# A change to a kernel

A Trainium2 kernel in raw Bass. Each change is traced through the code before it is run; then its result is given, and at the end why.

## The inputs

From the reference program:

~~~python
kernel_name = 'mk_xattn_ffn_d1_seqx_r8_0a059a'
~~~

The reference program's inputs, by name, type and shape:

~~~text
x: float32 [4, 256, 256]
ctx_1024: float32 [4, 256, 128]
L0_xattn_in_proj_w: float32 [256, 128]
L0_xattn_conv_w: float32 [256, 4]
L0_xattn_conv_b: float32 [256]
L0_xattn_x_proj_w: float32 [40, 256]
L0_xattn_dt_proj_w: float32 [256, 8]
L0_xattn_dt_proj_b: float32 [256]
L0_xattn_A_log: float32 [256, 16]
L0_xattn_D: float32 [256]
L0_ffn_Wg: float32 [256, 8]
L0_ffn_w1: float32 [8, 256, 1024]
L0_ffn_w2: float32 [8, 1024, 256]
~~~

## The kernel

This version passes the check below. Parts that the changes do not touch are left out, as marked.

~~~python
from contextlib import ExitStack
import numpy as np
import concourse.bass as bass
from concourse import mybir
F32 = mybir.dt.float32
F32R = mybir.dt.float32r
BF16 = mybir.dt.bfloat16
U32 = mybir.dt.uint32
ALU = mybir.AluOpType
ACT = mybir.ActivationFunctionType
AX = mybir.AxisListType
P = 128
B, L, DM = 4, 256, 256
DC = 128
DI, DS, TAPS, DR = 256, 16, 4, 8
EC = DI // P
T = B * L
TILES = T // P
BT = L // P
NE, TOPK, DFF = 8, 2, 1024
CAP = (5 * T * TOPK // NE + 3) // 4
SLOTS = NE * CAP
ET = (CAP + P - 1) // P
EROWS = [min(P, CAP - t * P) for t in range(ET)]
FC = DFF // P
KC = DM // P
ROW = DM + 2
DROPPED = 8192.0
EPS = 1e-5
CB, DSK, CONVW, ALOG = 0, 1, 2, 2 + TAPS
DTB = ALOG + DS
NCH = DTB + 1
CID, CTRI, CDST = 0, P, 2 * P
CIOTA = CDST + TILES
CBASE = CIOTA + NE
CEND = CBASE + BT * NE
NCONST = CEND + BT * NE
BC = 2 * DS
XPC = 2 * BC
WP = 4
FP = FC // WP
PAIRS = DS // 2
STEPS = B * PAIRS
DRING = 4
CASTS = 2
HRING = 3
SUMS = 2
SLOTS_DA = 2
W1_LATER = 4
EXP_SET = "natural_log_exp_and_others"
YBANK, CBANK, BBANK, WBANK, DABANK = 0, 1, 2, 3, 4
V0BANK = DABANK + 2
XBANK = [CBANK] + [BBANK] * (B - 1)
TOPAT = 2 * BT * NE
FAR = 8192.0
def c_bank(g):
    return WBANK if g == STEPS - 1 else CBANK
def cols(b):
    return slice(b * L, (b + 1) * L)
def tiles_range(b):
    return range(b * BT, (b + 1) * BT)
def tiles_of(b):
    return slice(b * BT, (b + 1) * BT)
def build(nc, x, ctx_t, inproj_t, xproj_t, dt_small, conv_w, chan, wg, w1, w2, consts, slot_numbers, sel,
          out):
    xe_dram = nc.dram_tensor("expert_rows", [SLOTS, ROW], F32, kind="Internal").ap()
    b_dram = nc.dram_tensor("b_rows", [B, DS, L], F32, kind="Internal").ap()
    with ExitStack() as ctx:
        def alloc(stack, name, shape, dt=F32):
            return stack.enter_context(nc.sbuf_tensor(name, shape, dt))
        def sb(name, shape, dt=F32):
            return alloc(ctx, name, shape, dt)
# ... lines 73 to 85 left out
        onesf = sb("onesf", [P, P])
        fill = sb("fill", [P, ROW])
        nhalf = sb("nhalf", [P, TILES])
        stats = sb("stats", [P, TILES, 6])
# ... lines 90 to 119 left out
        def sm(name, shape, dt=F32):
            return alloc(scan_mem, name, shape, dt)
# ... lines 122 to 154 left out
        ps = ctx.enter_context(nc.psum_tensor("ps", [P, 8, 2 * L], F32))
        y = ps[:, YBANK, :].rearrange("p (t e) -> p t e", e=DI)
        def by_chunk(bank):
            return ps[:, bank, :].rearrange("p (c t) -> p c t", c=EC)
        def decays(r):
            return ps[:, DABANK + 2 * r:DABANK + 2 * r + 2, :]
        s = {n: ctx.enter_context(nc.semaphore(n)) for n in (
            "ones_made ctx_in0 ctx_in inp_in dts_in xps_in x_in0 x_in small_in sel_in sel_done w1_in w2_in xe_in fill_made xe_filled "
            "cw_in ch_in cw_done a_done const_done xe0_psum wdt_psum wdt_done cv_step cv_done conv_psum u_done "
            "xp_psum hi_done brow_done brow_out b_lo_in b_hi_in stack_done v_psum "
# ... lines 165 to 173 left out
        def _(sp):
# ... lines 175 to 183 left out
            def spread_b(b):
                sp.wait_ge(s["brow_done"], b + 1)
                sp.dma_start(b_dram[b], brow[0:DS, :]).then_inc(s["brow_out"], 16)
                sp.wait_ge(s["brow_out"], 16 * (b + 1))
                if b >= 2:
                    sp.wait_ge(s["dbu_done"], PAIRS * (b - 1) - 1)
                for name, n0, n1 in (("b_lo_in", 0 if b else 2 * CASTS, PAIRS), ("b_hi_in", PAIRS, DS)):
                    sp.dma_start(bsb[b % 2][:, n0:n1, :], b_dram[b:b + 1, n0:n1, :].to_broadcast([P, n1 - n0, L])
                                 ).then_inc(s[name], 16)
            def x1_to_out(b):
                sp.wait_ge(s["x1_done"], b + 1)
                sp.dma_start(out[cols(b)].rearrange("(t p) d -> p t d", p=P), x1[:, tiles_of(b), :]
                             ).then_inc(s["x1_out"], 16)
            spread_b(0)
            sp.wait_ge(s["fill_made"], 1)
            sp.dma_start(xe_dram.rearrange("(t p) r -> p t r", p=P),
                         fill[:, None, :].to_broadcast([P, SLOTS // P, ROW])).then_inc(s["xe_filled"], 16)
            spread_b(1)
            spread_b(2)
# ... lines 203 to 210 left out
            def rows_in(e):
                sp.dma_start(xe[:, 0:2, :], xe_dram[e * CAP:e * CAP + 2 * P].rearrange("(t p) r -> p t r", p=P)).then_inc(s["xe_in"], 16)
                sp.dma_start(xe[0:EROWS[2], 2, :], xe_dram[e * CAP + 2 * P:(e + 1) * CAP]).then_inc(s["xe_in"], 16)
# ... lines 214 to 216 left out
            def w1_load(e):
                sp.wait_ge(s["w1hi_done"], WP * e)
                sp.wait_ge(s["w1lo_done"], WP * e)
                sp.dma_start(w1raw[:], w1[e]).then_inc(s["w1_in"], 16)
# ... lines 221 to 241 left out
        def _(pool):
            nc.gpsimd.memset(onesf[:], 1.0).then_inc(s["ones_made"], 1)
            nc.gpsimd.memset(ones[:], 1.0)
            nc.gpsimd.memset(nhalf[:], -0.5)
            nc.gpsimd.memset(fill[:, 0:DM + 1], 0.0)
            nc.gpsimd.memset(fill[:, DM + 1:ROW], DROPPED).then_inc(s["fill_made"], 1)
            def z_rstd(n, tiles):
                pool.wait_ge(s["z_stats"], n)
                nc.gpsimd.tensor_scalar(vz[:, tiles], mvz[:, tiles, 1], EPS, None, ALU.add).then_inc(s["z_var"], 1)
                pool.wait_ge(s["z_var"], n)
                nc.gpsimd.tensor_tensor(rz[:, tiles], vz[:, tiles], nhalf[:, tiles], ALU.pow
                                        ).then_inc(s["z_rstd"], 1)
                pool.wait_ge(s["z_rstd"], n)
                nc.gpsimd.tensor_tensor(pmz[:, tiles], mvz[:, tiles, 0], rz[:, tiles], ALU.mult
                                        ).then_inc(s["z_mean"], 1)
                pool.wait_ge(s["z_mean"], n)
                nc.gpsimd.tensor_scalar(nmz[:, tiles], pmz[:, tiles], -1.0, None, ALU.mult
                                        ).then_inc(s["z_scale"], 1)
# ... lines 260 to 286 left out
            def softplus_d(b):
                pool.wait_ge(s["sp_exp"], b + 1)
                nc.gpsimd.tensor_scalar(spd, spe, 1.0, -1.0, ALU.add, ALU.add).then_inc(s["sp_d"], 1)
            def softplus_w(b):
                pool.wait_ge(s["sp_t"], b + 1)
                pool.wait_ge(s["sp_d"], b + 1)
                nc.gpsimd.tensor_tensor(spt, spt, spd, ALU.subtract).then_inc(s["sp_w"], 1)
            def softplus_delta(b):
                pool.wait_ge(s["sp_ln"], b + 1)
                pool.wait_ge(s["sp_w"], b + 1)
                nc.gpsimd.tensor_tensor(delta[:, :, cols(b)], spl, spt, ALU.add).then_inc(s["delta_done"], EC)
            def delta_u(b):
                pool.wait_ge(s["delta_done"], EC * (b + 1))
                nc.gpsimd.tensor_tensor(du[:, :, cols(b)], delta[:, :, cols(b)], u[:, :, cols(b)], ALU.mult
                                        ).then_inc(s["du_done"], 1)
            def add_x(b):
                pool.wait_ge(s["gate_done"], b + 1)
                nc.gpsimd.tensor_tensor(x1[:, tiles_of(b), :], x1[:, tiles_of(b), :], xnat[:, tiles_of(b), :], ALU.add
                                        ).then_inc(s["x1_done"], 1)
            def row_rstd(b):
                pool.wait_ge(s["ln_var"], b + 1)
                nc.gpsimd.tensor_scalar(vx[:, tiles_of(b)], mvx[:, tiles_of(b), 1], EPS, None, ALU.add
                                        ).then_inc(s["ln_eps"], 1)
                pool.wait_ge(s["ln_eps"], b + 1)
                nc.gpsimd.tensor_tensor(rx[:, tiles_of(b)], vx[:, tiles_of(b)], nhalf[:, tiles_of(b)], ALU.pow
                                        ).then_inc(s["ln_rstd"], 1)
            def send(j):
                b = j // BT
                pool.wait_ge(s["gates_done"], b + 1)
                pool.wait_ge(s["slots_done"], b + 1)
                pool.wait_ge(s["xn_done"], j + 1)
                for k in range(TOPK):
                    nc.gpsimd.indirect_dma_start(
                        xe_dram, bass.IndirectOffsetOnAxis(ap=sloti[:, j, k:k + 1], axis=0),
                        xrow[:, j, k, :], None, bounds_check=SLOTS - 1, oob_is_err=False
                    ).then_inc(s["scattered1" if b == B - 1 else "scattered0"], 16)
            for j in range(1, STEPS):
                b, p = divmod(j - DRING, PAIRS)
                if b >= 1 and p == 0:
                    add_x(b - 1)
                if b >= 1 and p == (1 if b == B - 1 else 2):
                    row_rstd(b - 1)
                if b >= 0 and b + 1 < B:
                    if p == 3:
                        softplus_d(b + 1)
                        softplus_w(b + 1)
                    if p == 4:
                        softplus_delta(b + 1)
                        delta_u(b + 1)
                if b == 0 and p == 5:
                    z_rstd(2, slice(BT, TILES))
                if b == 2 and p in (1, 5):
                    if p == 1:
                        pool.wait_ge(s["xe_filled"], 16)
                    send(0 if p == 1 else 1)
                if b == 3 and p in (2, 3):
                    send(p)
                drive(j)
# ... lines 345 to 355 left out
            def low_w2(e, m):
                fs = slice(m * FP, (m + 1) * FP)
                pool.wait_ge(s["w2hi_done"], WP * e + m + 1)
                nc.gpsimd.tensor_tensor(w2lo[:, fs, :], w2raw[:, fs, :], w2hi[:, fs, :].bitcast(F32),
                                        ALU.subtract).then_inc(s["w2lo_done"], 1)
            def fetch(e):
                pool.wait_ge(s["meta_done"], 2 * (e + 1))
                if e >= 1:
                    pool.wait_ge(s["res_out"], 16 * ET * e)
                for t in range(ET):
                    nc.gpsimd.indirect_dma_start(
                        so_far[0:EROWS[t], t, :], None, out,
                        bass.IndirectOffsetOnAxis(ap=dst[0:EROWS[t], e * ET + t, :], axis=0),
                        bounds_check=T - 1, oob_is_err=False).then_inc(s[f"so_far_in{t}"], 16)
            def send_results(e):
                for t in range(ET):
                    pool.wait_ge(s["r_done"], ET * e + t + 1)
                    nc.gpsimd.indirect_dma_start(
                        out, bass.IndirectOffsetOnAxis(ap=dst[0:EROWS[t], e * ET + t, :], axis=0),
                        eo[0:EROWS[t], t, :], None, bounds_check=T - 1, oob_is_err=False
                    ).then_inc(s["res_out"], 16)
            pool.wait_ge(s["xthi_done"], KC)
# ... lines 378 to 380 left out
            for e in range(NE):
                pool.wait_ge(s["w2_in"], 16 * (e + 1))
                for m in range(WP // 2 if e == NE - 1 else WP):
                    low_w2(e, m)
                    if m == WP // 2 - 1 and e >= 1:
                        send_results(e - 1)
                fetch(e)
            send_results(NE - 1)
        @block.scalar
        def _(act):
# ... lines 391 to 393 left out
            act.dma_start(cwb[:], conv_w[None, :, :].to_broadcast([P, TAPS, DI])).then_inc(s["cw_in"], 16)
            nc.scalar.preload_act_table(ACT.Silu)
            def z_silu(tiles, scaled):
                act.wait_ge(s["z_scale"], scaled)
                for j in tiles:
                    ins = nc.scalar.activation(zs[:, j, :], xnat[:, j, :], ACT.Silu,
                                               bias=nmz[:, j:j + 1], scale=rz[:, j:j + 1])
                ins.then_inc(s["zs_done"], 1)
            def u_silu(b, bank):
                act.wait_ge(s["conv_psum"], b)
                for c in range(EC):
                    nc.scalar.activation(u[:, c, cols(b)], by_chunk(bank)[:, c, :], ACT.Silu,
                                         bias=ch[:, c, CB:CB + 1]).then_inc(s["u_done"], 1)
            def hi_rows(b):
                nc.scalar.activation(stack[:, cols(b)], ps[0:XPC, XBANK[b], 0:L], ACT.Copy).then_inc(s["hi_done"], 1)
            def b_rows(b):
                act.wait_ge(s["xp_psum"], b + 1)
                if b:
                    act.wait_ge(s["brow_out"], 16 * b)
                nc.scalar.activation(brow[0:DS, :], ps[0:DS, XBANK[b], 0:L], ACT.Copy).then_inc(s["brow_done"], 1)
            def decay_exps(b, bank):
                act.wait_ge(s["v_psum"], b + 1)
                if b:
                    act.wait_ge(s["delta_done"], EC * b)
                    nc.scalar.activation(spe, by_chunk(bank), ACT.Abs).then_inc(s["sp_abs"], 1)
                else:
                    for c in range(EC):
                        nc.scalar.activation(spe[:, c, :], ps[:, bank + c, 0:L], ACT.Abs,
                                             bias=ch[:, c, DTB:DTB + 1]).then_inc(s["sp_abs"], 1)
                act.wait_ge(s["sp_abs"], EC + b)
                nc.scalar.activation(spe, spe, ACT.Exp, scale=-1.0).then_inc(s["sp_exp"], 1)
            def logs(b):
                act.wait_ge(s["sp_exp"], b + 1)
                nc.scalar.activation(spl, spe, ACT.Ln, bias=1.0).then_inc(s["sp_ln"], 1)
            def z_turned(b):
                act.wait_ge(s["zt_psum"], b + 1)
                nc.scalar.activation(zst[:, tiles_of(b), :], ps[:, WBANK, :].rearrange("p (j d) -> p j d", j=BT),
                                     ACT.Copy).then_inc(s["zt_done"], 1)
            def b_copy(j, bank):
                act.wait_ge(s["b_psum"], j + 1)
                nc.scalar.activation(bsb[0][:, 2 * j:2 * j + 2, :], by_chunk(bank), ACT.Copy
                                     ).then_inc(s["b_done"], 1)
            def decay(g):
                b, p = divmod(g, PAIRS)
                for c in range(EC):
                    if c or g < SLOTS_DA:
                        act.wait_ge(s["scan_done"], g + 1)
                    else:
                        act.wait_ge(s["half_done"], g - SLOTS_DA + 1)
                    act.wait_ge(s["delta_done"], EC * b + c + 1)
                    for i in range(2):
                        n = 2 * p + i
                        ins = nc.scalar.activation(
                            decays(g % SLOTS_DA)[:, c, i * L + 1:(i + 1) * L],
                            delta[:, c, b * L + 1:(b + 1) * L],
                            ACT.Exp, scale=anegs[:, c, n:n + 1])
                    ins.then_inc(s["da_done"], 1)
            def x1_turned(b):
                act.wait_ge(s["xt_psum"], b + 1)
                if b:
                    act.wait_ge(s["lg_psum"], b)
                nc.scalar.activation(xnt[:], by_chunk(BBANK), ACT.Copy).then_inc(s["xt_done"], 1)
            def normalise(j):
                act.wait_ge(s["ln_scale"], j // BT + 1)
                nc.scalar.activation(xrow[:, j, :, 0:DM],
                                     x1[:, j:j + 1, :].to_broadcast([P, TOPK, DM]), ACT.Identity,
                                     bias=nmx[:, j:j + 1], scale=rx[:, j:j + 1]).then_inc(s["xn_done"], 1)
            def row_scales(b):
                act.wait_ge(s["ln_rstd"], b + 1)
                nc.scalar.activation(nrx[:, tiles_of(b)], rx[:, tiles_of(b)], ACT.Copy, scale=-1.0
                                     ).then_inc(s["ln_neg"], 1)
                act.wait_ge(s["ln_neg"], b + 1)
                for j in range(b * BT, (b + 1) * BT):
                    ins = nc.scalar.activation(nmx[:, j:j + 1], mvx[:, j, 0:1], ACT.Copy, scale=nrx[:, j:j + 1])
                ins.then_inc(s["ln_scale"], 1)
            def top_exp(b):
                act.wait_ge(s["oh_done"], b + 1)
                for j in range(b * BT, (b + 1) * BT):
                    ins = nc.scalar.activation(ntop[:, j:j + 1], top[:, j, 0:1], ACT.Copy, scale=nrx[:, j:j + 1])
                ins.then_inc(s["top_bias"], 1)
                act.wait_ge(s["top_bias"], b + 1)
                for j in range(b * BT, (b + 1) * BT):
                    ins = nc.scalar.activation(etop[:, j, :], top[:, j, :], ACT.Exp, bias=ntop[:, j:j + 1],
                                               scale=rx[:, j:j + 1])
                ins.then_inc(s["top_exp"], 1)
            def split_w1(e, m):
                fs = slice(m * FP * P, (m + 1) * FP * P)
                act.wait_ge(s["w1_in"], 16 * (e + 1))
                act.wait_ge(s["h_psum"], FC * e)
                nc.scalar.activation(w1hi[:, :, fs], w1raw[:, :, fs], ACT.Copy
                                     ).then_inc(s["w1hi_done"], 1)
            act.wait_ge(s["wdt_psum"], 1)
            nc.scalar.activation(wdt[:], ps[:, YBANK, :].rearrange("p (k d) -> p k d", k=EC), ACT.Copy
                                 ).then_inc(s["wdt_done"], 1)
            act.wait_ge(s["ch_in"], 16)
            for c in range(EC):
                act.wait_ge(s["cv_done"], c + 1)
                nc.scalar.activation(u[:, c, cols(0)], conv0[:, c, :], ACT.Silu, bias=ch[:, c, CB:CB + 1]
                                     ).then_inc(s["u_done"], 1)
            nc.scalar.preload_act_table_set(EXP_SET)
            nc.scalar.activation(anegs[:], ch[:, :, ALOG:ALOG + DS], ACT.Exp).then_inc(s["a_exp"], 1)
            act.wait_ge(s["sel_in"], 16)
            nc.scalar.activation(sels[:], brow[0:XPC, 0:BC], ACT.Copy).then_inc(s["sel_done"], 1)
            decay_exps(0, V0BANK)
            logs(0)
            b_copy(0, BBANK)
            act.wait_ge(s["sel_done"], 1)
            b_rows(0)
            hi_rows(0)
            b_copy(1, WBANK)
            act.wait_ge(s["a_neg"], 1)
            decay(0)
            decay(1)
            def silu_pieces(b, bank, tiles, scaled):
                nc.scalar.preload_act_table(ACT.Silu)
                u_silu(b, bank)
                z_silu(tiles, scaled)
                nc.scalar.preload_act_table_set(EXP_SET)
            for g in range(STEPS):
                b, p = divmod(g, PAIRS)
                if g + 2 < STEPS:
                    decay(g + 2)
                nb = b + 1
                if g == 0:
                    silu_pieces(1, YBANK, range(BT), 1)
                if b == 0 and p == 6:
                    silu_pieces(2, WBANK, range(BT, 3 * BT), 2)
                if b == 1 and p == 6:
                    silu_pieces(3, WBANK, range(3 * BT, TILES), 2)
                if nb < B:
                    if p == (1 if b else 2):
                        b_rows(nb)
                        hi_rows(nb)
                    if p == 2:
                        decay_exps(nb, WBANK)
                        logs(nb)
                if b >= 1:
                    if p == (2 if b == B - 1 else 3):
                        x1_turned(b - 1)
                    if p == (3 if b == B - 1 else 5):
                        row_scales(b - 1)
                        for j in range((b - 1) * BT, b * BT):
                            normalise(j)
                    if p == (4 if b == B - 1 else 6):
                        top_exp(b - 1)
                if b == B - 1 and p in (1, 4):
                    for m in range(WP // 2):
                        split_w1(0, m + (WP // 2 if p == 4 else 0))
                if p == (7, 7, 6, 2)[b]:
                    z_turned(b)
            x1_turned(B - 1)
            row_scales(B - 1)
            for j in range((B - 1) * BT, TILES):
                normalise(j)
            top_exp(B - 1)
            def split_w2(e, m):
                fs = slice(m * FP, (m + 1) * FP)
                act.wait_ge(s["w2_in"], 16 * (e + 1))
                act.wait_ge(s["o_psum"], e)
                nc.scalar.activation(w2hi[:, fs, :], w2raw[:, fs, :], ACT.Copy).then_inc(s["w2hi_done"], 1)
            def rows_hi(e):
                act.wait_ge(s["xet_psum"], e + KC)
                nc.scalar.activation(xthi[:, :, bass.ds(e * CAP, CAP)], ps[:, 6:8, 0:CAP], ACT.Copy
                                     ).then_inc(s["xthi_done"], 1)
            def hidden_hi(e, f):
                act.wait_ge(s["h_psum"], e * FC + f + 1)
                nc.scalar.activation(hthi[:, f, :], ps[:, f % 4, 0:CAP], ACT.Relu).then_inc(s["hthi_done"], 1)
            def expert(e, first, last):
                for f in range(FC):
                    hidden_hi(e, f)
                    if f < WP:
                        split_w2(e, f)
                if not last:
                    rows_hi(e + 1)
                    for m in range(WP):
                        split_w1(e + 1, m)
                if last:
                    for c in range(KC):
                        act.wait_ge(s["o_psum"], NE + c)
                        nc.scalar.activation(eot[:, c, :], ps[:, 4 + c, 0:CAP], ACT.Copy
                                             ).then_inc(s["o_done"], 1)
                else:
                    act.wait_ge(s["o_psum"], e + 1)
                    nc.scalar.activation(eot[:], ps[:, 4:6, 0:CAP], ACT.Copy).then_inc(s["o_done"], 1)
            for c in range(KC):
                act.wait_ge(s["xet_psum"], c + 1)
                nc.scalar.activation(xthi[:, c, 0:CAP], ps[:, 6 + c, 0:CAP], ACT.Copy
                                     ).then_inc(s["xthi_done"], 1)
            expert(0, True, False)
            with act.Fori(1, NE - 1) as e:
                expert(e, False, False)
            expert(NE - 1, False, True)
        @block.tensor
        def _(pe):
            pe.wait_ge(s["ones_made"], 1)
            def keep_clock(n, bank):
                for _ in range(n):
                    nc.tensor.matmul(ps[:, bank, 0:P], onesf[:], onesf[:], start=True, stop=True)
            def x_proj(b, c, bank):
                return nc.tensor.matmul(ps[0:XPC, bank, 0:L], xps[:, c, :], u[:, c, cols(b)],
                                        start=(c == 0), stop=(c == EC - 1))
            def dt_bias(bank):
                for c in range(EC):
                    nc.tensor.matmul(by_chunk(bank)[:, c, :], dts[0:1, 2 * DI + c * P:2 * DI + (c + 1) * P],
                                     onesf[0:1, 0:1].to_broadcast([1, L]), start=(c == 0), stop=False,
                                     skip_group_check=True)
            def dt_part(b, k, bank):
                for c in range(EC):
                    ins = nc.tensor.matmul(by_chunk(bank)[:, c, :], wdt[:, k, c * P:(c + 1) * P],
                                           u[:, k, cols(b)], start=False, stop=(k == EC - 1),
                                           skip_group_check=True)
                return ins
            def first_dt(k):
                for c in range(EC):
                    ins = nc.tensor.matmul(ps[:, V0BANK + c, 0:L], wdt[:, k, c * P:(c + 1) * P], u[:, k, cols(0)],
                                           start=(k == 0), stop=(k == EC - 1))
                return ins
            def conv(b, c, bank):
                acc = by_chunk(bank)[:, c, :]
                for k in range(TAPS):
                    ins = nc.tensor.matmul(acc[:, k:L], cwb[:, TAPS - 1 - k, c * P:(c + 1) * P],
                                           ctxs[:, b * L:(b + 1) * L - k], start=(c == 0 and k == 0),
                                           stop=(k == TAPS - 1), skip_group_check=True)
                if c == EC - 1:
                    ins.then_inc(s["conv_psum"], 1)
            def z_turn(b):
                for n in range(2 * BT):
                    j, c = 2 * b + n // 2, n % 2
                    ins = nc.tensor.transpose(
                        ps[:, WBANK, n * P:(n + 1) * P],
                        zs[:, 2 * b + c, (j % 2) * P:(j % 2 + 1) * P], ident)
                ins.then_inc(s["zt_psum"], 1)
            def b_cast(j, bank):
                for i in range(2):
                    n = 2 * j + i
                    for c in range(EC):
                        ins = nc.tensor.matmul(ps[:, bank, i * L:(i + 1) * L], xps[:, c, n:n + 1].to_broadcast([P, P]),
                                               u[:, c, cols(0)], start=(i == 0 and c == 0), stop=(c == EC - 1),
                                               skip_group_check=True)
                ins.then_inc(s["b_psum"], 1)
            def c_cast(g):
                b, p = divmod(g, PAIRS)
                pe.wait_ge(s["stack_done"], b + 1)
                if g == STEPS - 1:
                    pe.wait_ge(s["zt_done"], B)
                elif g:
                    pe.wait_ge(s["mult_done"], g)
                for i in range(2):
                    n = DS + 2 * p + i
                    ins = nc.tensor.matmul(ps[:, c_bank(g), i * L:(i + 1) * L], sels[:, n:n + 1].to_broadcast([XPC, P]),
                                           stack[:, cols(b)], start=(i == 0), stop=True, skip_group_check=True)
                ins.then_inc(s["c_psum"], 1)
            def open_sums(b):
                for t in range(BT):
                    for c in range(EC):
                        nc.tensor.matmul(y[:, t, c * P:(c + 1) * P],
                                         u[:, c, b * L + t * P:b * L + (t + 1) * P], diagd[:, c, :],
                                         start=(t == 0 and c == 0), stop=False, skip_group_check=True)
            def add_state(g, tiles):
                pe.wait_ge(s["mult_done"], g + 1)
                for t in tiles:
                    for c in range(EC):
                        for i in range(2):
                            ins = nc.tensor.matmul(y[:, t, c * P:(c + 1) * P],
                                                   hc[g % SUMS][:, c, i, t * P:(t + 1) * P], ident, start=False,
                                                   stop=(g % PAIRS == PAIRS - 1), is_transpose=True,
                                                   skip_group_check=True)
                return ins
            def turn(rows, first, last):
                for c in range(KC):
                    for t in range(BT):
                        ins = nc.tensor.matmul(
                            ps[:, BBANK, (2 * c + t) * P:(2 * c + t + 1) * P],
                            rows[:, t, c * P:(c + 1) * P], ident, start=(first and c == 0 and t == 0), stop=last,
                            is_transpose=True, skip_group_check=True)
                return ins
            def turn_x1(b):
                pe.wait_ge(s["x1_done"], b + 1)
                turn(x1[:, tiles_of(b), :], True, True).then_inc(s["xt_psum"], 1)
            def logits(b):
                pe.wait_ge(s["wg_done"], 1)
                pe.wait_ge(s["xt_done"], b + 1)
                for t in range(BT):
                    for c in range(KC):
                        ins = nc.tensor.matmul(ps[:, BBANK, t * NE:(t + 1) * NE],
                                               xnt[:, c, t * P:(t + 1) * P], wgs[:, c, :],
                                               start=(t == 0 and c == 0), stop=(c == KC - 1),
                                               skip_group_check=True)
                ins.then_inc(s["lg_psum"], 1)
            def counts(b):
                pe.wait_ge(s["oh_done"], b + 1)
                before = ps[:, BBANK, 0:BT * NE].rearrange("p (t e) -> p t e", e=NE)
                nc.tensor.matmul(before, onesf[0:1, :], cst[0:1, CBASE:CBASE + BT * NE].rearrange("p (t e) -> p t e", e=NE),
                                 start=True, stop=False, skip_group_check=True)
                for k in range(TOPK):
                    last = nc.tensor.matmul(before, tri[:], oh[:, tiles_of(b), k, :], start=False, stop=False,
                                            skip_group_check=True)
                    for t in range(1, BT):
                        last = nc.tensor.matmul(before[:, t:BT, :], ones[:], oh[:, b * BT:(b + 1) * BT - t, k, :],
                                                start=False, stop=False, skip_group_check=True)
                    for j in range(b * BT):
                        last = nc.tensor.matmul(before, ones[:], oh[:, j:j + 1, k, :].to_broadcast([P, BT, NE]),
                                                start=False, stop=False, skip_group_check=True)
                last.then_inc(s["pos_psum"], 1)
            keep_clock(6, V0BANK)
            pe.wait_ge(s["inp_in"], 16)
            pe.wait_ge(s["ctx_in0"], 16)
            for c, bank in ((0, WBANK), (1, CBANK)):
                nc.tensor.matmul(ps[:, bank, 0:L], inps[:, c * P:(c + 1) * P], ctxs[:, cols(0)],
                                 start=True, stop=True).then_inc(s["xe0_psum"], 1)
            keep_clock(2, BBANK)
            pe.wait_ge(s["dts_in"], 16)
            for k in range(EC):
                ins = nc.tensor.matmul(ps[:, YBANK, k * DI:(k + 1) * DI], dts[:, DI + k * P:DI + (k + 1) * P],
                                       dts[:, 0:DI], start=(k == 0), stop=True, skip_group_check=True)
            ins.then_inc(s["wdt_psum"], 1)
            keep_clock(6, BBANK)
            pe.wait_ge(s["wdt_done"], 1)
            for k in range(EC):
                pe.wait_ge(s["u_done"], k + 1)
                ins = first_dt(k)
            ins.then_inc(s["v_psum"], 1)
            def project(b, bank):
                for c in range(EC):
                    ins = x_proj(b, c, bank)
                ins.then_inc(s["xp_psum"], 1)
            pe.wait_ge(s["xps_in"], 16)
            b_cast(0, BBANK)
            project(0, XBANK[0])
            b_cast(1, WBANK)
            pe.wait_ge(s["ctx_in"], 16)
            pe.wait_ge(s["cw_done"], 1)
            conv(1, 0, YBANK)
            pe.wait_ge(s["sel_done"], 1)
            pe.wait_ge(s["brow_done"], 1)
            c_cast(0)
            conv(1, 1, YBANK)
            pe.wait_ge(s["small_in"], 32)
            pe.wait_ge(s["b_done"], 1)
            for c in range(KC):
                ins = nc.tensor.matmul(ps[:, BBANK, 0:NE], onesf[:], wgs[:, c, :], start=(c == 0),
                                       stop=(c == KC - 1))
            ins.then_inc(s["wg_psum"], 1)
            for g in range(STEPS):
                b, p = divmod(g, PAIRS)
                nb = b + 1
                if b >= 1:
                    if p == (3 if b == B - 1 else 4):
                        logits(b - 1)
                    if p == (4 if b == B - 1 else 6):
                        counts(b - 1)
                if g + 1 < STEPS:
                    c_cast(g + 1)
                if p == 0:
                    if b == 0:
                        pe.wait_ge(s["a_done"], 1)
                        pe.wait_ge(s["u_done"], 2 * EC)
                    else:
                        pe.wait_ge(s["gate_done"], b)
                    open_sums(b)
                add_state(g, range(BT)).then_inc(s["ysum_done"], 1)
                if b == 0 and p == 1:
                    pe.wait_ge(s["u_done"], EC * 2)
                    pe.wait_ge(s["wg_done"], 1)
                    pe.wait_ge(s["b_done"], CASTS)
                    project(1, XBANK[1])
                    dt_bias(WBANK)
                    dt_part(1, 0, WBANK)
                    dt_part(1, 1, WBANK).then_inc(s["v_psum"], 1)
                if b >= 1 and nb < B:
                    if p == 0:
                        pe.wait_ge(s["zt_done"], b)
                        dt_bias(WBANK)
                        dt_part(nb, 0, WBANK)
                    if p == 1:
                        dt_part(nb, 1, WBANK).then_inc(s["v_psum"], 1)
                if b + 2 < B and p in (3, 4):
                    pe.wait_ge(s["sp_t"], nb + 1)
                    conv(b + 2, p - 3, WBANK)
                if p == (6, 6, 5, 1)[b]:
                    pe.wait_ge(s["zs_done"], (1, 2, 2, 3)[b])
                    if b + 2 < B:
                        pe.wait_ge(s["u_done"], EC * (b + 3))
                    elif nb < B:
                        pe.wait_ge(s["sp_t"], nb + 1)
                    else:
                        pe.wait_ge(s["zt_done"], b)
                    z_turn(b)
                if b == B - 1 and p == 5:
                    pe.wait_ge(s["slots_done"], B - 1)
                    turn(xnat[:, tiles_of(B - 1), :], True, False)
                if b + 2 < B and p == 7:
                    if b:
                        pe.wait_ge(s["slots_done"], b)
                    project(b + 2, XBANK[b + 2])
                if b >= 1 and p == (1 if b == B - 1 else 2):
                    if nb < B:
                        pe.wait_ge(s["stack_done"], nb + 1)
                        pe.wait_ge(s["brow_done"], nb + 1)
                    else:
                        pe.wait_ge(s["slots_done"], b - 1)
                    turn_x1(b - 1)
            def place_rows(c):
                for t in range(ET):
                    nc.tensor.matmul(ps[:, 6 + c, t * P:t * P + EROWS[t]],
                                     xe[0:EROWS[t], t, c * P:(c + 1) * P],
                                     cst[0:EROWS[t], CID:CID + EROWS[t]], start=(t == 0), stop=False,
                                     skip_group_check=True)
            pe.wait_ge(s["scan_done"], SLOTS_DA + STEPS)
            keep_clock(4, DABANK)
            pe.wait_ge(s["gate_done"], B)
            turn(zst[:, tiles_of(B - 1), :], False, True).then_inc(s["xt_psum"], 1)
            keep_clock(3, DABANK)
            logits(B - 1)
            pe.wait_ge(s["xe_in"], 32)
            place_rows(0)
            counts(B - 1)
            place_rows(1)
            def split_mm(out_, hi_a, lo_a, hi_b, lo_b, start, stop):
                nc.tensor.matmul(out_, hi_a, hi_b, start=start, stop=False)
                nc.tensor.matmul(out_, hi_a, lo_b, start=False, stop=False)
                return nc.tensor.matmul(out_, lo_a, hi_b, start=False, stop=stop)
            def turn_rows(e):
                pe.wait_ge(s["xe_in"], 32 * (e + 1))
                for c in range(KC):
                    for t in range(ET):
                        ins = nc.tensor.transpose(ps[:, 6 + c, t * P:t * P + EROWS[t]],
                                                  xe[0:EROWS[t], t, c * P:(c + 1) * P],
                                                  cst[0:EROWS[t], CID:CID + EROWS[t]])
                ins.then_inc(s["xet_psum"], 1)
            def turn_results(e, chunks=range(KC)):
                for t in range(ET):
                    for c in chunks:
                        ins = nc.tensor.transpose(
                            ps[0:EROWS[t], 6 + t // 2, (t % 2) * DM + c * P:(t % 2) * DM + (c + 1) * P],
                            eot[:, c, t * P:t * P + EROWS[t]], ident)
                return ins
            def expert(e, first, last):
                slots = bass.ds(e * CAP, CAP)
                def hidden_part(f, c):
                    fs = slice(f * P, (f + 1) * P)
                    return split_mm(ps[:, f % 4, 0:CAP], w1hi[:, c, fs], w1lo[:, c, fs],
                                    xthi[:, c, slots], xtlo[:, c, slots], c == 0, c == KC - 1)
                if first:
                    for c in range(KC):
                        pe.wait_ge(s["xthi_done"], c + 1)
                        pe.wait_ge(s["xtlo_done"], c + 1)
                        for f in range(4):
                            if c == 0 and f % FP == 0:
                                pe.wait_ge(s["w1lo_done"], f // FP + 1)
                            ins = hidden_part(f, c)
                            if c == KC - 1:
                                ins.then_inc(s["h_psum"], 1)
                else:
                    pe.wait_ge(s["xthi_done"], e + KC)
                    pe.wait_ge(s["xtlo_done"], e + KC)
                for f in range(4 if first else 0, FC):
                    if f % FP == 0:
                        pe.wait_ge(s["w1hi_done"], WP * e + f // FP + 1)
                        pe.wait_ge(s["w1lo_done"], WP * e + f // FP + 1)
                    if f >= 4:
                        pe.wait_ge(s["htlo_done"], e * FC + f - 3)
                    for c in range(KC):
                        ins = hidden_part(f, c)
                    ins.then_inc(s["h_psum"], 1)
                    if f == 1 and not first:
                        pe.wait_ge(s["o_done"], e)
                        turn_results(e - 1).then_inc(s["r_psum"], 1)
                if not last and not first:
                    pe.wait_ge(s["r_done"], ET * e)
                    turn_rows(e + 1)
                def out_part(f, c):
                    cs = slice(c * P, (c + 1) * P)
                    return split_mm(ps[:, 4 + c, 0:CAP], w2hi[:, f, cs], w2lo[:, f, cs],
                                    hthi[:, f, :], htlo[:, f, :], f == 0, f == FC - 1)
                for c in range(KC if last else 1):
                    for f in range(FC):
                        if first and f == 4:
                            turn_rows(1)
                        if f % FP == 0:
                            pe.wait_ge(s["w2hi_done"], WP * e + f // FP + 1)
                            pe.wait_ge(s["w2lo_done"], WP * e + f // FP + 1)
                        pe.wait_ge(s["htlo_done"], e * FC + f + 1)
                        if last:
                            ins = out_part(f, c)
                        else:
                            for cc in range(KC):
                                ins = out_part(f, cc)
                    ins.then_inc(s["o_psum"], 1)
            for c in range(KC):
                for t in range(BT):
                    pe.wait_ge(s["takes_done"], t + 1)
                    pe.wait_ge(s["xn_done"], (B - 1) * BT + t + 1)
                    ins = nc.tensor.matmul(ps[:, 6 + c, 0:CAP], xrow[:, (B - 1) * BT + t, 0, c * P:(c + 1) * P],
                                           takes[:, t, :], start=False, stop=(t == BT - 1),
                                           skip_group_check=True)
                ins.then_inc(s["xet_psum"], 1)
            pe.wait_ge(s["slots_done"], B)
            expert(0, True, False)
            with pe.Fori(1, NE - 1) as e:
                expert(e, False, False)
            expert(NE - 1, False, True)
            pe.wait_ge(s["r_done"], ET * (NE - 1))
            for c in range(KC):
                pe.wait_ge(s["o_done"], NE + c)
                ins = turn_results(NE - 1, [c])
            ins.then_inc(s["r_psum"], 1)
        @block.vector
        def _(dve):
            linked = [0]
            def link(ins):
                linked[0] += 1
                ins.then_inc(s["dve_step"], 1)
                dve.wait_ge(s["dve_step"], linked[0])
            def open_slot(r):
                nc.vector.memset(decays(r).rearrange("p b (n t) -> p b n t", t=L)[:, :, :, 0:1], 0.0
                                 ).then_inc(s["scan_done"], 1)
            def z_stats(tiles):
                for j in tiles:
                    ins = nc.vector.bn_stats(stats[:, j, :], xnat[:, j, :])
                return ins
            def z_variance(tiles, ins):
                link(ins)
                for j in tiles:
                    ins = nc.vector.bn_aggr(mvz[:, j, :], stats[:, j, :])
                ins.then_inc(s["z_stats"], 1)
            def lo_rows(b):
                dve.wait_ge(s["hi_done"], b + 1)
                dve.wait_ge(s["brow_done"], b + 1)
                nc.vector.tensor_tensor(stack[BC:2 * BC, cols(b)], ps[BC:2 * BC, XBANK[b], 0:L],
                                        stack[BC:2 * BC, cols(b)].bitcast(F32), ALU.subtract
                                        ).then_inc(s["stack_done"], 1)
            def softplus_t(b, bank):
                dve.wait_ge(s["sp_exp"], b + 1)
                if b:
                    dve.wait_ge(s["delta_done"], EC * b)
                nc.vector.scalar_tensor_tensor(out=spt, in0=by_chunk(bank), scalar=0.0, in1=spe,
                                               op0=ALU.max, op1=ALU.add).then_inc(s["sp_t"], 1)
            open_slot(0)
            dve.wait_ge(s["ch_in"], 16)
            dve.wait_ge(s["xe0_psum"], EC)
            for k, c, steps in ((0, 0, 0), (0, 1, 0), (1, 0, 1), (2, 0, 3), (1, 1, 2), (3, 0, 4), (2, 1, 5), (3, 1, 6)):
                bank = (WBANK, CBANK)[c]
                tap = ch[:, c, CONVW + TAPS - 1 - k:CONVW + TAPS - k]
                if k == 0:
                    ins = nc.vector.tensor_scalar(conv0[:, c, :], ps[:, bank, 0:L], tap, None, ALU.mult)
                else:
                    dve.wait_ge(s["cv_step"], steps)
                    ins = nc.vector.scalar_tensor_tensor(
                        out=conv0[:, c, k:L], in0=ps[:, bank, 0:L - k], scalar=tap, in1=conv0[:, c, k:L],
                        op0=ALU.mult, op1=ALU.add)
                ins.then_inc(s["cv_done" if k == TAPS - 1 else "cv_step"], 1)
            dve.wait_ge(s["x_in0"], 16)
            z_variance(range(BT), z_stats(range(BT)))
            dve.wait_ge(s["a_exp"], 1)
            nc.vector.tensor_scalar(anegs[:], anegs[:], -1.0, None, ALU.mult).then_inc(s["a_neg"], 1)
            for c in range(EC):
# ... lines 951 to 988 left out
            def mult(g):
                dve.wait_ge(s["scan_done"], SLOTS_DA + g + 1)
                dve.wait_ge(s["c_psum"], g + 1)
                if g >= SUMS:
                    dve.wait_ge(s["ysum_done"], g - SUMS + 1)
                nc.vector.tensor_tensor(hc[g % SUMS][:].rearrange("p c n t -> p c (n t)"),
                                        h[g % HRING][:].rearrange("p c n t -> p c (n t)"),
                                        ps[:, c_bank(g):c_bank(g) + 1, :].to_broadcast([P, EC, 2 * L]),
                                        ALU.mult).then_inc(s["mult_done"], 1)
            def gate_y(b):
                dve.wait_ge(s["zt_done"], b + 1)
                dve.wait_ge(s["ysum_done"], PAIRS * (b + 1))
                rows = (zst if b == B - 1 else x1)[:, tiles_of(b), :]
                nc.vector.tensor_tensor(rows, y[:], zst[:, tiles_of(b), :], ALU.mult).then_inc(s["gate_done"], 1)
            def row_stats(b):
                dve.wait_ge(s["x1_done"], b + 1)
                for j in range(b * BT, (b + 1) * BT):
                    ins = nc.vector.bn_stats(stats[:, j, :], x1[:, j, :])
                return ins
            def variance(b, ins):
                link(ins)
                for j in range(b * BT, (b + 1) * BT):
                    ins = nc.vector.bn_aggr(mvx[:, j, :], stats[:, j, :])
                ins.then_inc(s["ln_var"], 1)
# ... lines 1013 to 1016 left out
                def lg(j):
                    return ps[:, BBANK, (j % BT) * NE:(j % BT + 1) * NE]
# ... lines 1019 to 1030 left out
            def find_key(b):
                dve.wait_ge(s["oh_done"], b + 1)
                link(nc.vector.tensor_tensor(none0[:], oh[:, tiles_of(b), 0, 0], oh[:, tiles_of(b), 1, 0], ALU.add))
                link(nc.vector.tensor_scalar(none0[:], none0[:], -FAR, FAR, ALU.mult, ALU.add))
                dve.wait_ge(s["pos_psum"], b + 1)
                at = ps[:, BBANK, 0:BT * NE].rearrange("p (t e) -> p t e", e=NE)
                link(nc.vector.tensor_tensor(key[:], at[:, :, 0], none0[:], ALU.add))
                dve.wait_ge(s["numbers_in"], 16)
                for t in range(BT):
                    nc.vector.tensor_scalar(takes[:, t, :], numbers[:], key[:, t:t + 1], None, ALU.is_equal
                                            ).then_inc(s["takes_done"], 1)
            def place(b):
                tiles = tiles_of(b)
                dve.wait_ge(s["pos_psum"], b + 1)
                at = ps[:, BBANK, 0:BT * NE].rearrange("p (t e) -> p t e", e=NE)
                link(nc.vector.tensor_tensor(over[:], at, cst[:, CEND:CEND + BT * NE].rearrange("p (t e) -> p t e", e=NE),
                                             ALU.is_ge))
                link(nc.vector.scalar_tensor_tensor(out=place_of[:], in0=over[:], scalar=DROPPED, in1=at,
                                                    op0=ALU.mult, op1=ALU.add))
                link(nc.vector.tensor_tensor(ohc[:, tiles, :, :], oh[:, tiles, :, :],
                                             place_of[:, :, None, :].to_broadcast([P, BT, TOPK, NE]), ALU.mult))
                link(nc.vector.tensor_reduce(slot[:, tiles, :], ohc[:, tiles, :, :], AX.X, ALU.add))
                nc.vector.tensor_copy(sloti[:, tiles, :], slot[:, tiles, :]).then_inc(s["slots_done"], 1)
            def weigh(b):
                tiles = tiles_of(b)
                dve.wait_ge(s["top_exp"], b + 1)
                link(nc.vector.tensor_reduce(rsum[:, tiles], etop[:, tiles, :], AX.X, ALU.add))
                link(nc.vector.reciprocal(rsum[:, tiles], rsum[:, tiles]))
                dve.wait_ge(s["const_done"], 1)
                nc.vector.tensor_tensor(xrow[:, tiles, :, DM], etop[:, tiles, 0:TOPK],
                                        rsum[:, tiles, None].to_broadcast([P, BT, TOPK]), ALU.mult
                                        ).then_inc(s["gates_done"], 1)
            def low_w1(e, m):
                fs = slice(m * FP * P, (m + 1) * FP * P)
                dve.wait_ge(s["w1hi_done"], WP * e + m + 1)
                nc.vector.tensor_tensor(w1lo[:, :, fs], w1raw[:, :, fs], w1hi[:, :, fs].bitcast(F32),
                                        ALU.subtract).then_inc(s["w1lo_done"], 1)
            scan(0)
            lo_rows(0)
            for g in range(STEPS):
                b, p = divmod(g, PAIRS)
                if g + 1 < STEPS:
                    scan(g + 1)
                mult(g)
# ... lines 1075 to 1090 left out
                if b >= 1:
                    if p == 0:
                        gate_y(b - 1)
                    if p == (1 if b == B - 1 else 2):
                        variance(b - 1, row_stats(b - 1))
                if nb < B and p == (2 if b else 3):
                    softplus_t(nb, WBANK)
                if b >= 1:
# ... lines 1099 to 1114 left out
            def metas(e, first):
                if first:
                    dve.wait_ge(s["meta_in"], 32)
                else:
                    dve.wait_ge(s["xe_in"], 32 * (e + 1))
                for t0, t1, rows in ((0, 2, P), (2, 3, EROWS[2])):
                    tiles = bass.ds(e * ET + t0, t1 - t0)
                    two = meta0[0:rows, t0:t1, :] if first else xe[0:rows, t0:t1, DM:ROW]
                    nc.vector.tensor_copy(gates[0:rows, tiles, :], two[:, :, 0:1])
                    nc.vector.tensor_copy(dst[0:rows, tiles, :], two[:, :, 1:2]
                                          ).then_inc(s["meta_done"], 1)
            def rows_lo(e):
                slots = bass.ds(e * CAP, CAP)
                dve.wait_ge(s["xthi_done"], e + KC)
                nc.vector.tensor_tensor(xtlo[:, :, slots], ps[:, 6:8, 0:CAP], xthi[:, :, slots].bitcast(F32),
                                        ALU.subtract).then_inc(s["xtlo_done"], 1)
            def hidden_lo(e, f):
                dve.wait_ge(s["hthi_done"], e * FC + f + 1)
                nc.vector.scalar_tensor_tensor(out=htlo[:, f, :], in0=ps[:, f % 4, 0:CAP], scalar=0.0,
                                               in1=hthi[:, f, :].bitcast(F32), op0=ALU.max,
                                               op1=ALU.subtract).then_inc(s["htlo_done"], 1)
            def gated_rows(e):
                dve.wait_ge(s["r_psum"], e + 1)
                for t in range(ET):
                    dve.wait_ge(s[f"so_far_in{t}"], 16 * (e + 1))
                    rows = slice(0, EROWS[t])
                    nc.vector.scalar_tensor_tensor(
                        out=eo[rows, t, :], in0=ps[rows, 6 + t // 2, (t % 2) * DM:(t % 2 + 1) * DM],
                        scalar=gates[rows, bass.ds(e * ET + t, 1), 0], in1=so_far[rows, t, :],
                        op0=ALU.mult, op1=ALU.add).then_inc(s["r_done"], 1)
            def expert(e, first, last):
                for f in range(FC):
                    hidden_lo(e, f)
                    if f == 3 and not first:
                        gated_rows(e - 1)
                    if last and f in (5, 6):
                        m = WP // 2 + f - 5
                        fs = slice(m * FP, (m + 1) * FP)
# ... lines 1153 to 1156 left out
                if first:
                    metas(0, True)
                if not last:
                    metas(e + 1, False)
                    rows_lo(e + 1)
                    for m in range(WP):
                        low_w1(e + 1, m)
            for c in range(KC):
                dve.wait_ge(s["xthi_done"], c + 1)
                nc.vector.tensor_tensor(xtlo[:, c, 0:CAP], ps[:, 6 + c, 0:CAP], xthi[:, c, 0:CAP].bitcast(F32),
                                        ALU.subtract).then_inc(s["xtlo_done"], 1)
            expert(0, True, False)
            with dve.Fori(1, NE - 1) as e:
                expert(e, False, False)
            expert(NE - 1, False, True)
            gated_rows(NE - 1)
def kernel(x, ctx_1024, L0_xattn_in_proj_w, L0_xattn_conv_w, L0_xattn_conv_b, L0_xattn_x_proj_w,
# ... lines 1174 to 1177 left out
    def by_chunk(a):
        a = np.asarray(a)
        return a.reshape(a.shape[0] // P, P, -1).transpose(1, 0, 2)
# ... lines 1181 to 1193 left out
    consts[:, CBASE:CEND] = np.tile(CAP * np.arange(NE), BT)
    consts[:, CEND:NCONST] = np.tile(CAP * np.arange(1, NE + 1), BT)
    arrays = {
# ... lines 1197 to 1208 left out
        "sel": np.tile(np.eye(BC, dtype=np.float32), (2, 1)),
    }
    nc = bacc.Bacc("TRN2", target_bir_lowering=False, num_devices=1)
    ins, feed = {}, {}
    for name, a in arrays.items():
        a = np.ascontiguousarray(a)
        feed["in_" + name] = a
        ins[name] = nc.dram_tensor("in_" + name, a.shape, mybir.dt.from_np(a.dtype), kind="ExternalInput").ap()
    out = nc.dram_tensor("out", [T, DM], F32, kind="ExternalOutput").ap()
# ... lines 1218 to 1221 left out
~~~

## The check

Each version is built for the chip and then run in the instruction-level simulator with its race detector on. The run must end, and the outputs must be finite and agree with the reference within bounds. A version can fail by a data race, a semaphore race, a deadlock, NaN or inf, wrong values, a read of memory that it has not written, or a refusal by the build. The simulator fills memory that was never written with NaN and refuses most reads of bytes that still belong to an earlier tile. The race detector takes semaphore waits and drains, with what follows from them, as order. Queue order serves between TensorE's matmuls and transposes, except in the row-tile case below; on another engine it does not order a compute instruction's write after an earlier compute instruction's read, whatever the distance. It also counts as data races, when nothing orders them, two engines on one PSUM bank and 32-partition quadrant, reads included; two matmuls from different row tiles of one tiling mode into one bank and quadrant; and two Pool instructions in which different Q7 cores both read or both write the same 16 partitions, the cores being counted from each operand's start partition. A wait on an engine's compute instruction covers its earlier compute instructions. Most reads of SBUF or PSUM bytes last written under another tensor's name are refused, padding included.

## Change 1, to the kernel above

~~~diff
--- before.py
+++ after.py
@@ -586,6 +586,7 @@
         @block.tensor
         def _(pe):
             pe.wait_ge(s["ones_made"], 1)
+            pe.wait_ge(s["fill_made"], 1)
             def keep_clock(n, bank):
                 for _ in range(n):
                     nc.tensor.matmul(ps[:, bank, 0:P], onesf[:], onesf[:], start=True, stop=True)
@@ -659,6 +660,10 @@
                                                    stop=(g % PAIRS == PAIRS - 1), is_transpose=True,
                                                    skip_group_check=True)
                 return ins
+            def add_zeros(n):
+                for _ in range(n):
+                    nc.tensor.matmul(y[:, 0, 0:P], fill[:, 0:P], fill[:, 0:P], start=False, stop=False,
+                                     skip_group_check=True)
             def turn(rows, first, last):
                 for c in range(KC):
                     for t in range(BT):
@@ -752,6 +757,8 @@
                         pe.wait_ge(s["gate_done"], b)
                     open_sums(b)
                 add_state(g, range(BT)).then_inc(s["ysum_done"], 1)
+                if p in (2, 5, 6, 7) and g < STEPS - 1:
+                    add_zeros(3)
                 if b == 0 and p == 1:
                     pe.wait_ge(s["u_done"], EC * 2)
                     pe.wait_ge(s["wg_done"], 1)
~~~

### Trace

1. The hunks, in order.
 - Hunk 1: PE gains `pe.wait_ge(s["fill_made"], 1)` at its start.
 - Hunk 2: defines `add_zeros(n)`, which issues n matmuls of `fill[:, 0:P]` by `fill[:, 0:P]` into `y[:, 0, 0:P]`. That is YBANK 0, columns 0 to 127, all 128 partitions, `start=False, stop=False`.
 - Hunk 3: calls `add_zeros(3)` after `add_state(g, ...).then_inc(s["ysum_done"], 1)` when p is 2, 5, 6 or 7 and g < 31. No new semaphore or buffer appears.

2. Can the new wait block PE for ever? `fill_made` is incremented by Pool's fifth memset, which has no wait in front of it. Value 1 is reached once and never lowered in the printed code. The wait is met.

3. Is `fill` written before PE reads it? `nc.gpsimd.memset(fill[:, 0:DM + 1], 0.0)` covers columns 0 to 256, and the reads cover 0 to 127. The increment sits on the later memset of column 257, and a wait on a compute instruction covers its engine's earlier compute instructions. SP's DMA from `fill` only reads it. `fill` comes from `sb`, in the outer stack, and no printed line writes it again.

4. Are the operands legal? Both are fp32 SBUF at partition 0, K = 128, M = 128, and the output is 128 fp32 columns inside one bank. `keep_clock` has the same shape with `onesf`. The array is used whole, so no second row tile arises.

5. Do the values change? `open_sums(b)` starts the bank with `start=True` on its first matmul only, and its later ones set the bits of all columns. By the PSUM page of the Trainium skill a matmul without `first_mm` adds where the bit is set. The product is zero, so y[:, 0, 0:128] is unchanged. At p = 2 the order is open_sums, add_state(0), add_state(1), add_state(2), then zeros, all on PE in issue order.

6. Who else touches YBANK during the loop? ACT reads it in `u_silu(1, YBANK)` at g = 0. PE's `open_sums(0)` is behind `pe.wait_ge(s["u_done"], 2 * EC)`, so that read has finished before any zeros. The other reader is `gate_y(b)` on DVE, reading `y[:]`.

7. Are the zeros at p = 2, 5 and 6 ordered before gate_y(b)? It waits `ysum_done >= PAIRS * (b + 1)`. For b = 0 that is 8, met by the increment on add_state(7). The zeros at g = 2, 5 and 6 are issued before add_state(7), and PE matmuls complete in program order, so the wait covers them.

8. And the zeros at p = 7? For g = 7 the PE order is c_cast(8), add_state(7) with `ysum_done` to 8, then three zero matmuls, then `project(2, XBANK[2])`. The eighth increment fires on add_state's last matmul, ahead of the zeros. DVE at g = 8 does scan(9), mult(8), then gate_y(0). Is anything waited there that follows the zeros?
 - mult(8) waits `c_psum >= 9`, from c_cast(8), issued before add_state(7), and `ysum_done >= 7`.
 - `zt_done >= 1` comes from ACT's z_turned(0), which waits for `zt_psum` from z_turn(0), issued at g = 6.
 - The xp_psum increment of project(2) follows the zeros, but ACT consumes it in b_rows(2) at g = 9, after the gate's place on DVE.
 - c_cast(9) follows the zeros, yet `c_psum >= 10` is waited only in mult(9), after gate_y(0).
 
 The body of scan and DVE lines 1075 to 1090 are left out. None of the printed waits covers the zeros.

9. Does PE itself hold the zeros back? Between add_state(7) and add_zeros(3) stands no wait. `pe.wait_ge(s["gate_done"], b)` sits before open_sums(1), after the zeros. So the TensorE write to bank 0 and DVE's read of bank 0, same columns and quadrants, are unordered in both directions.

10. Later repeats: g = 15 with gate_y(1), waiting 16, and g = 23 with gate_y(2), waiting 24, show the same pattern. At g = 31 the test `g < STEPS - 1` is false, so gate_y(3) has no trailing zeros.

11. Could the next batch be spoiled? open_sums(b + 1) comes after the zeros in PE order and restarts the bank, so no value drifts into it. Since zeros are added, the sums stay finite and right; the fault is one of ordering.

12. Weighing: waits, operands and values hold. The three matmuls after the last `ysum_done` increment of batches 0, 1 and 2 write YBANK with nothing ordering them against gate_y's read. The race detector counts two engines on one bank and quadrant. The forecast is a data race, first at g = 7 against gate_y(0).

Verdict before the run: it fails with a data race (chance of passing: 4 in 100).

### Result

The version failed with a data race.

~~~text
PsumBankConflict: PSUM bank conflict (core 0): DVE READ(ps) and the earlier PE WRITE(ps) both use PSUM bank 0, partitions 0-31, and nothing orders them: the earlier instruction is PE instruction #160 and engine DVE is only synchronized with PE instructions through #157.
Prior Instruction I-1546 :  PE Matmult out=[dt.float32@ps_set:[[4096, 128], [1, 128]]] in=[dt.float32@fill_set:[[258, 128], [1, 128]], dt.float32@fill_set:[[258, 128], [1, 128]]] start_tensor_calc=False stop_tensor_calc=False tile_size=(128, 128) tile_position=(0, 0) 
Current Instruction I-2736 : DVE TensorTensor wait:S[ysum_done]>=8 out=[dt.float32@x1_set:[[2048, 128], [1, 512]]] in=[dt.float32@ps_set:[[4096, 128], [1, 512]], dt.float32@zst_set:[[2048, 128], [1, 512]]] op=AluOpType.mult  update:S[gate_done]++1
  Fi
~~~

## Trying a fix

Step 8 found this: `ysum_done` >= 8 on the DVE TensorTensor covers PE through #157, and #160 is the third zero matmul on `fill` in bank 0. A repair must put `add_zeros(3)` ahead of the increment, which also mends g = 15 and 23 from step 10.

~~~diff
--- before.py
+++ after.py
@@ -757,7 +757,7 @@
                         pe.wait_ge(s["gate_done"], b)
                     open_sums(b)
-                add_state(g, range(BT)).then_inc(s["ysum_done"], 1)
                 if p in (2, 5, 6, 7) and g < STEPS - 1:
                     add_zeros(3)
+                add_state(g, range(BT)).then_inc(s["ysum_done"], 1)
                 if b == 0 and p == 1:
                     pe.wait_ge(s["u_done"], EC * 2)
~~~

Every zero matmul now precedes the last matmul of `add_state(g)`, so the wait of `gate_y(b)` covers it. The zeros still follow `open_sums(b)`, hence `gate_done` of the batch before, and they add zero to opened columns. No wait or count changes, so no deadlock is added. The remaining risk is a left-out line that touches YBANK, or a second fault hidden behind the first; both look small. Chance of passing: 94 in 100.

The patched version passed the check.

The run confirms that the zeros may stand ahead of the increment; the patched version was not run on a chip. The patch cures the fault and keeps all the zeros. At p = 2, 5 and 6 the zeros raced with nothing, and moving them makes no later `mult` wait for more: `mult(g + 2)`, where there is one, already waited for them through `c_psum`, since `c_cast(g + 2)` is issued after them. Moving only those of p = 7 would do. The word "must" before the patch was too strong: a separate increment after the zeros, awaited by `gate_y`, would also order them. The places g = 15 and 23 were not tested alone.

## Why change 1 failed

A wait on an engine's compute instruction covers the compute instructions issued before it and nothing after it; that MATMULs complete in program order is from the TensorE page of the Trainium skill. Before the change, `add_state` at p = 7 was the batch's last write to YBANK, and it carried the increment. The PSUM page makes the fault real on a chip: a TensorE write and a VectorE read in one bank and quadrant at once raise `PSUM_COLLISION`, and the reader mostly gets wrong data.

The trace in hindsight. The forecast was right, and by the real cause. Step 8 decided it, and step 9 adds that PE's own wait comes too late.

One clause of step 5 is inexact: the later matmuls of `open_sums` write only columns 128 to 511, and the bits of columns 0 to 127, where the zeros go, are set by its first matmul, the one with `start=True`. The step's conclusion stands.

Step 8 left open `scan` and the omitted DVE lines; the message settles that they hold no covering wait for this pair. The pass of the patched version also supports steps 2 to 5: the `fill_made` wait, the operands and the zero sums were accepted. The failing run stopped at the first gate, so the repeats of step 10 were never shown to fail.

To carry over. When matmuls are added to a PSUM bank that another engine later reads, check whether they are issued before or after the increment which that reader awaits, above all at the last trip of each batch.
